# A change to a kernel

A Trainium2 kernel in raw Bass for eight cores. Each change is traced through the code before it is run; then its result is given, and at the end why.

## The inputs

From the reference program:

~~~python
kernel_name = 'mk_seq_postln_d1_jaxref_1024_f1c22a'
~~~

The reference program's inputs, by name, type and shape, before any split over the cores:

~~~text
L0_attn_src: float32 [2, 8192, 1024]
L0_attn_ln1_g: float32 [1024]
L0_attn_ln1_b: float32 [1024]
L0_attn_ln2_g: float32 [1024]
L0_attn_ln2_b: float32 [1024]
L0_attn_W1: float32 [1024, 4096]
L0_attn_b1: float32 [4096]
L0_attn_W2: float32 [4096, 1024]
L0_attn_b2: float32 [1024]
L0_ffn_Wg: float32 [8, 1024]
L0_ffn_bg: float32 [8]
L0_ffn_w1: float32 [8, 2048, 1024]
L0_ffn_w2: float32 [8, 1024, 1024]
~~~

## The kernel

This version passes the check below. Parts that the changes do not touch are left out, as marked.

~~~python
import numpy as np
import ml_dtypes
import concourse.bass as bass
import concourse.mybir as mybir
from concourse.bass_utils import run_bass_kernel_spmd
F32 = mybir.dt.float32
BF16 = mybir.dt.bfloat16
I32 = mybir.dt.int32
U32 = mybir.dt.uint32
AF = mybir.ActivationFunctionType
ALU = mybir.AluOpType
AX = mybir.AxisListType
NCORES = 8
T = 2048
HALO = 256
TH = T + 2 * HALO
D = 1024
DC = 8
H = 16
S = 8192
DFF = 4096
NHC = DFF // 128
NT = T // 128
NKT = TH // 128
NB = NT // 2
E = 8
MDFF = 2048
LN_EPS = 1e-5
CAP = 640
CT = CAP // 128
CH = CAP // 2
NSLOT = E * CAP
ROW = 1088
BIG = 4096.0
W_CT = 512
# ... lines 36 to 41 stand in the diff
    def __init__(self, nc, name):
        self.h = nc.alloc_semaphore(name)
        self.n = 0
    def inc(self, instr, k=1):
        instr.then_inc(self.h, k)
        self.n += k
        return (self.h, self.n)
    def now(self):
        return (self.h, self.n)
class Bump:
    def __init__(self, lo, hi):
        self.at, self.hi = lo, hi
    def take(self, nbytes):
        o = (self.at + 31) // 32 * 32
        self.at = o + nbytes
        assert self.at <= self.hi, (self.at, self.hi)
        return o
class Builder:
# ... lines 60 to 62 left out
        self.te, self.ve, self.se, self.sy, self.ge = nc.tensor, nc.vector, nc.scalar, nc.sync, nc.gpsimd
# ... lines 64 to 73 left out
    def wait(self, eng, *toks):
        for tok in toks:
            if tok is None:
                continue
            h, n = tok
            key = (eng.engine, id(h))
            if self.seen.get(key, 0) >= n:
                continue
            self.seen[key] = n
            eng.wait_ge(h, n)
    def dram(self):
# ... lines 85 to 87 left out
        self.d_srcTB = ext("srcTB", [NKT, 128, DC, 128])
        self.d_srcP = ext("srcP", [TH, D])
        self.d_w1 = ext("w1", [D, DFF])
        self.d_w2 = ext("w2", [DFF, D])
        self.d_b1T = ext("b1T", [128, NHC])
        self.d_rows = ext("rows", [5, D])
        self.d_bg = ext("bg", [1, E])
        self.d_wgT = ext("wgT", [D, E])
        self.d_mw1 = ext("mw1", [E, D, MDFF])
        self.d_mw2 = ext("mw2", [E, D, D])
        self.d_ident = ext("identm", [128, 128], BF16)
        self.d_tri = ext("tri", [128, 2, 128], BF16)
        self.d_sut = ext("sut", [128, 128], BF16)
        self.d_vones = ext("vones", [128, NKT], BF16)
        self.d_misc = ext("misc", [128, 48])
# ... lines 103 to 108 stand in the diff
        def at(name, shape, dt, off):
            return nc.alloc_sbuf_tensor_at(name, shape, dt, offset=off).ap()
# ... lines 111 to 114 left out
        self.IDENT = con("ident_s", [128, 128], BF16)
        self.TRI = con("tri_s", [128, 2, 128], BF16)
        self.SUT = con("sut_s", [128, 128], BF16)
        self.ONESB = con("onesb_s", [128, 128], BF16)
        self.WG = con("wg_s", [128, DC, E], F32)
        self.WGC = con("wgc_s", [128, DC, 2 * E], BF16)
        self.BG = con("bg_s", [128, E], F32)
        self.B1T = con("b1t_s", [128, NHC], F32)
        self.MISC = con("misc_s", [128, 48], F32)
        self.VONES = con("vones_s", [128, NKT], BF16)
# ... lines 125 to 132 left out
        self.BASEC = con("basec_s", [128, E], F32)
# ... lines 134 to 158 left out
        W2O = W1O + 65536
        RO = W2O + 65536
        self.W1 = at("w1_s", [128, DC, DFF], BF16, W1O)
        self.W2 = at("w2_s", [128, NHC, D], BF16, W2O)
        nb = Bump(RO, SBUF_END)
        u01 = nb.take(2 * 4096)
        g1o = nb.take(4096)
# ... lines 166 to 181 stand in the diff
                  at("u2", [128, D], F32, u23), at("u3", [128, D], F32, u23 + 4096)]
# ... lines 183 to 194 stand in the diff
        self.W2E = [at(f"w2e{k}", [128, DC, D], BF16, W2O + 16384 * k) for k in range(2)]
        w = Bump(W2O + 32768, W2O + 65536)
        self.XT = [at(f"xt{k}", [128, DC, CAP], BF16, w.take(DC * CAP * 2)) for k in range(2)]
# ... lines 198 to 212 left out
        self.PS = nc.alloc_psum_tensor("ps", [128, 8, 512], F32).ap()
        self.PSB = self.PS.bitcast(BF16)
    def sems(self):
# ... lines 216 to 224 stand in the diff
        self.cG1 = Ctr(nc, "c_g1")
# ... lines 226 to 229 left out
        self.cXI = Ctr(nc, "c_xi")
        self.cSC = [Ctr(nc, f"c_sc{k}") for k in range(2)]
        self.cE1 = [Ctr(nc, f"c_e1{k}") for k in range(2)]
        self.cE2 = [Ctr(nc, f"c_e2{k}") for k in range(2)]
        self.cXG = [Ctr(nc, f"c_xg{k}") for k in range(2)]
        self.cGA = [Ctr(nc, f"c_ga{k}") for k in range(8)]
        self.cGS = [Ctr(nc, f"c_gs{k}") for k in range(8)]
        self.cOS = [Ctr(nc, f"c_os{k}") for k in range(3)]
    def preload_set(self, name):
        from concourse.hw_specs import get_activation_tables
        names = list(get_activation_tables(self.nc.m.arch).keys())
        self.se.add_instruction(mybir.InstLoadActFuncSet(
            name=self.nc.get_next_instruction_name(), act_func_set_id=names.index(name),
            ins=[], outs=[]))
    def stats(self, k, src):
        ve, sV = self.ve, self.sV
        ve.bn_stats(self.ST[k][:, 0:6], src[:, 0:512])
        self.wait(ve, sV.inc(ve.bn_stats(self.ST[k][:, 6:12], src[:, 512:1024])))
        self.wait(ve, sV.inc(ve.bn_aggr(self.MV[k], self.ST[k])))
        return sV.inc(ve.tensor_scalar_add(self.VE[k], self.MV[k][:, 1:2], LN_EPS))
# ... lines 250 to 318 stand in the diff
        t = self.sT.inc(te.matmul(self.PS[:, 0, :], self.SRCB[0:64, 2, 0, :], self.SRCB[0:64, 0:4, 0, :],
# ... lines 320 to 330 left out
        self.v_negm = self.sV.inc(ve.tensor_scalar(self.NEGM, self.PS[:, 1, 0:1], -1.0, 24.0, ALU.mult, ALU.add))
    def attention(self):
        te, ve, se, sy, ge = self.te, self.ve, self.se, self.sy, self.ge
        sT, sV, sS = self.sT, self.sV, self.sS
        PS, ES = self.PS, self.ES
        NU = NT * 8
        t_qk, t_pv, s_ex, v_mk, v_ev = {}, {}, {}, {}, {}
        self.wait(se, self.v_negm)
        self.wait(te, self.v_negm)
        tri = self.TRI.unsqueeze(1).broadcast_to([128, 2, 2, 128])
        def qk(n):
            i, hp = divmod(n, 8)
            b0 = 3 * (n % 2)
            if hp == 0:
                self.wait(te, *(self.k_tok[i + j] for j in range(5)))
# ... lines 346 to 359 left out
        def ex(n):
            b0 = 3 * (n % 2)
            self.wait(se, t_qk[n])
# ... lines 363 to 374 left out
        def pv(n):
# ... lines 376 to 378 left out
            if hp == 0:
                self.wait(te, *(self.vt_tok[i + j] for j in range(5)))
            if hp % 3 == 0 and g >= 2:
                self.wait(te, v_ev[g - 2])
            self.wait(te, v_mk[n])
            mm = None
            for hf in range(2):
                c0 = 65 * (2 * (hp % 3) + hf)
                for j in range(5):
                    mm = te.matmul(PS[:, bank, c0:c0 + 65],
                                   ES[:, n % 4, 640 * hf + 128 * j:640 * hf + 128 * j + 128],
# ... lines 390 to 395 stand in the diff
                return
            g = group(n)
            bank, k = 6 + g % 2, g % 2
            h0 = 6 * (hp // 3)
            nh = 6 if hp != 7 else 4
            p = PS[:, bank, 0:65 * nh].rearrange("p (h c) -> p h c", c=65)
            self.wait(ve, t_pv[n])
            self.wait(ve, sV.inc(ve.reciprocal(self.RD[k][:, 0:nh], p[:, :, 64])))
# ... lines 404 to 419 stand in the diff
                ex(n)
# ... lines 421 to 424 left out
            if 0 <= n - 4 < NU:
# ... lines 426 to 436 stand in the diff
    def load_u(self, t, *free):
        sy = self.sy
        self.wait(sy, self.ys_tok[t], *free)
        self.u_tok[t] = self.cU[t % 4].inc(sy.dma_start(out=self.U[t % 4], in_=self.d_y[128 * t:128 * t + 128, :]), 16)
    def load_sb(self, t, *free):
        sy, ge = self.sy, self.ge
        self.wait(sy, *free)
        self.sbl_tok[t] = self.cSB[t % 2].inc(
            sy.dma_start(out=self.SB[t % 2], in_=self.d_srcP[HALO + 128 * t:HALO + 128 * t + 128, :]), 16)
    def add_sb(self, t):
        ge = self.ge
        self.wait(ge, self.sbl_tok[t], self.g2_tok)
        self.p_sb[t] = self.sP.inc(ge.tensor_add(self.SB[t % 2], self.SB[t % 2], self.B2L))
    def prep_stats(self, t):
        self.wait(self.ve, self.u_tok[t])
        k = t % 2
        self.p_r1[t] = self.rstd(k, self.stats(k, self.U[t % 4]))
    def prep_affine(self, t):
        ve, se, ge, sV = self.ve, self.se, self.ge, self.sV
        k, u = t % 2, self.U[t % 4]
        self.wait(ve, self.g1_tok)
# ... lines 458 to 469 stand in the diff
        mm = None
# ... lines 471 to 474 left out
    def prep_ut(self, t, *free):
        se = self.se
        self.t_ut[t] = self.transpose8(self.UBF, self.s_ub[t])
        self.wait(se, self.t_ut[t], *free)
        c = 128 * (t % 2)
        self.x_bank3 = self.s_ut[t] = self.sS.inc(
            se.copy(self.UT[:, :, c:c + 128], self.PSB[:, 3, :].rearrange("p (c n) -> p c n", c=DC)))
    def post(self, t):
# ... lines 483 to 489 stand in the diff
        self.wait(ve, sV.inc(ve.scalar_tensor_tensor(u, u, self.MV[k][:, 0:1], self.G2, ALU.subtract, ALU.mult)))
        self.wait(ve, p, self.p_sb[t])
        self.v_sb[t] = sV.inc(ve.scalar_tensor_tensor(u, u, self.RS[k], self.SB[t % 2], ALU.mult, ALU.add))
        self.wait(ve, self.v_sb[t])
        p = self.rstd(k, self.stats(k, u))
        self.wait(ve, p)
# ... lines 496 to 516 stand in the diff
            se.copy(self.HT, self.PSB[:, 3, :].rearrange("p (c n) -> p c n", c=DC)))
    def gate_lo(self, t):
        te, se = self.te, self.se
        self.wait(te, self.s_ht[t], self.v_cum.get(t - 1))
        mm = None
        for dc in range(DC):
            mm = te.matmul(self.PS[:, 2, 0:16], self.HT[:, dc, :], self.WGC[:, dc, :], start=(dc == 0), stop=False)
        t_h = self.sT.inc(mm)
        self.t_lo[t] = tok = self.transpose8(self.LO, self.v_lo[t])
        self.wait(se, tok, t_h)
        self.x_bank3 = self.s_lt[t] = self.sS.inc(
            se.copy(self.HT, self.PSB[:, 3, :].rearrange("p (c n) -> p c n", c=DC)))
    def gate_mm(self, t):
        te, ve, se, sV = self.te, self.ve, self.se, self.sV
        g, PS = self.G, self.PS
        self.wait(te, self.s_lt[t])
        mm = None
        for dc in range(DC):
            mm = te.matmul(PS[:, 2, 0:8], self.HT[:, dc, :], self.WGC[:, dc, 0:8], start=False, stop=(dc == DC - 1))
        self.t_glo[t] = self.sT.inc(mm)
        w = lambda ins: self.wait(ve, sV.inc(ins))
        iota = self.MISC[:, 0:16].rearrange("p (a e) -> p a e", a=2)
        self.wait(ve, self.t_glo[t])
# ... lines 540 to 546 left out
        w(ve.max_index(g["ix"], g["srt"], g["lg"]))
# ... lines 548 to 563 stand in the diff
        self.wait(ve, s_ex)
        w(ve.tensor_scalar_add(g["df"], g["ex"], 1.0))
        w(ve.reciprocal(g["w"][:, 0:1], g["df"]))
        w(ve.tensor_mul(g["w"][:, 1:2], g["ex"], g["w"][:, 0:1]))
# ... lines 568 to 580 stand in the diff
                out=self.d_xg, out_offset=bass.IndirectOffsetOnAxis(ap=self.SI[t % 2][:, a:a + 1], axis=0),
                in_=hii, in_offset=None, bounds_check=self.r_slot, oob_is_err=False), 16)
# ... lines 583 to 627 stand in the diff
                bank = n % 2
# ... lines 629 to 634 left out
                t1 = sT.inc(mm)
# ... lines 636 to 697 stand in the diff
        v_fl = sV.inc(ve.tensor_scalar(self.FLAG, g["df"], float(CAP), None, ALU.is_gt))
# ... lines 699 to 701 left out
        with nc.If(over > 0):
            saved = dict(self.seen)
            self.dense()
# ... lines 705 to 728 stand in the diff
                out=self.XGI[e % 2],
# ... lines 730 to 738 left out
        na = nb = 0
        def transposes(e, t):
# ... lines 741 to 743 left out
            bank = 4 + 2 * r
# ... lines 745 to 747 left out
            if t == 0 and e >= 2:
                self.wait(te, t_w1[e - 2])
            mm = None
            for dc in range(DC):
# ... lines 752 to 760 stand in the diff
        for t in range(CT):
            transposes(0, t)
        s_sg, v_a = {}, {}
# ... lines 764 to 771 stand in the diff
                self.wait(ge, p0, xg_tok[e])
                if e >= 1:
                    self.wait(ge, *(gs_tok[CT * (e - 1) + x] for x in range(CT)))
                if gi >= 8:
                    self.wait(ge, gs_tok[gi - 8], v_o[gi - 8])
                ga_tok[gi] = self.cGA[sl].inc(ge.indirect_dma_start(
# ... lines 778 to 783 stand in the diff
                ra, rb = na % 2, nb % 2
# ... lines 785 to 807 left out
                if j == 0 and e >= 1:
                    self.wait(ve, t_w2[e - 1, CT - 1])
                v_a[n] = sV.inc(ve.tensor_mul(self.AB[:, j, :].rearrange("p (x n) -> p x n", x=2),
                                              self.SG[n % 2].rearrange("p (x n) -> p x n", x=2),
# ... lines 812 to 817 stand in the diff
                sl = gi % 8
# ... lines 819 to 832 left out
                self.wait(ve, t_w2[e, t], ga_tok[gi])
# ... lines 834 to 844 left out
                def finish(gi=gi, sl=sl, q=q, p_r=p_r, k=k, t=t, e=e):
                    o = gi % 3
                    self.wait(ve, p_r, os_tok.get(gi - 3))
# ... lines 848 to 850 left out
                    os_tok[gi] = self.cOS[o].inc(ge.indirect_dma_start(
# ... lines 852 to 862 stand in the diff
            self.wait(ge, c.now())
        for c in self.cGS:
            self.wait(ge, c.now())
    def dense(self):
        nc = self.nc
        te, ve, se, sy, ge = self.te, self.ve, self.se, self.sy, self.ge
        fT, fV, fS, fP = (Ctr(nc, "f_" + x) for x in "tvsp")
        fD, fO = Ctr(nc, "f_d"), Ctr(nc, "f_o")
        PS, PSB = self.PS, self.PSB
        end_b = (self.t_f1end, self.t_f2end, self.v_cum[NT - 1], self.s_lt[NT - 1],
                 *(self.sc_tok[t] for t in (NT - 2, NT - 1)),
# ... lines 874 to 879 stand in the diff
# ... lines 880 to 882 left out
            self.wait(ge, fD.now())
            d_x = fD.inc(ge.dma_start(out=self.FY, in_=rows), 16)
            self.wait(te, d_x)
            for t in range(4):
                if t:
                    self.wait(te, fS.now())
# ... lines 889 to 895 left out
            self.wait(te, fS.now())
# ... lines 897 to 933 left out
            for t in range(4):
# ... lines 935 to 942 left out
                self.wait(sy, v_end)
                o_tok = fO.inc(sy.dma_start(out=self.d_out[512 * c + 128 * t:512 * c + 128 * t + 128, :], in_=self.FO), 16)
        self.wait(sy, o_tok)
# ... lines 946 to 950 left out
def make_inputs(core, X):
    bf = ml_dtypes.bfloat16
    b, t0 = core // 4, 2048 * (core % 4)
    src = np.asarray(X["L0_attn_src"][b], np.float32)
    pad = np.zeros((TH, D), np.float32)
    lo, hi = max(0, t0 - HALO), min(S, t0 + T + HALO)
# ... lines 957 to 961 left out
    q = np.arange(128)[None, :]
# ... lines 963 to 968 stand in the diff
# ... lines 969 to 995 left out
~~~

## The check

Each version is built for the chip and then run in the instruction-level simulator with its race detector on. The run must end, and the outputs must be finite and agree with the reference within bounds. A version can fail by a data race, a semaphore race, a deadlock, NaN or inf, wrong values, a read of memory that it has not written, or a refusal by the build. The simulator fills memory that was never written with NaN and refuses most reads of bytes that still belong to an earlier tile.

## Change 1, to the kernel above

~~~diff
--- before.py
+++ after.py
@@ -36,6 +36,7 @@
 W_F = 520
 W_S = 528
 W_T = 536
+PRE = (0, 1, 2, 4, 6)
 SBUF_BASE = 16512
 SBUF_END = 229376 - 64
 class Ctr:
@@ -103,6 +104,8 @@
         self.d_out = nc.dram_tensor("out", [T, D], F32, kind="ExternalOutput").ap()
         self.d_y = nc.dram_tensor("y_d", [T, D], F32, kind="Internal").ap()
         self.d_acc = nc.dram_tensor("acc_d", [T, D], F32, kind="Internal").ap()
+        self.d_pw1 = nc.dram_tensor("pw1_d", [len(PRE), 128, DC, MDFF], BF16, kind="Internal").ap()
+        self.d_pw2 = nc.dram_tensor("pw2_d", [len(PRE), 128, DC, D], BF16, kind="Internal").ap()
         self.d_xg = nc.dram_tensor("xg_d", [NSLOT, ROW // 2], I32, kind="Internal").ap()
     def sbuf(self):
         nc = self.nc
@@ -166,16 +169,17 @@
         b1o = nb.take(4096)
         self.G1 = at("g1_s", [128, D], F32, g1o)
         self.B1 = at("b1_s", [128, D], F32, b1o)
+        self.UBF = at("ubf", [128, D], BF16, nb.take(2048))
         RA = nb.at
         a = Bump(RA, SBUF_END)
         self.SRCB = at("srcb", [128, 7, DC, 128], BF16, a.take(7 * 2048))
         self.VTOK = at("vtok", [128, 7, H, 65], BF16, a.take(7 * 2080))
-        self.VST = at("vst", [128, 2, D], BF16, a.take(2 * 2048))
-        self.ES = at("es", [128, 4, 1280], BF16, a.take(4 * 2560))
-        self.Y = at("ya", [128, 3, D], F32, a.take(3 * 4096))
-        self.TMP = at("tmpa", [128, 2, 384], F32, a.take(2 * 1536))
-        self.ONESF = at("onesf_s", [1, 128], F32, W2O)
-        self.IDENTF = at("identf_s", [128, 128], F32, W2O + 512)
+        self.SF = at("sf", [128, 6, D], F32, a.take(6 * 4096))
+        x = Bump(W2O + 49152, W2O + 65536)
+        self.ES = at("es", [128, 4, 1280], BF16, x.take(4 * 2560))
+        self.TMP = at("tmpa", [128, 2, 384], F32, x.take(2 * 1536))
+        self.ONESF = at("onesf_s", [1, 128], F32, x.take(512))
+        self.IDENTF = at("identf_s", [128, 128], F32, x.take(512))
         b = Bump(RA, SBUF_END)
         u23 = b.take(2 * 4096)
         self.U = [at("u0", [128, D], F32, u01), at("u1", [128, D], F32, u01 + 4096),
@@ -183,12 +187,12 @@
         self.HQ = at("hq", [128, NHC, 256], BF16, b.take(16384))
         self.UT = at("ut", [128, DC, 256], BF16, b.take(4096))
         self.G2 = at("g2_s", [128, D], F32, b.take(4096))
-        self.B2 = at("b2_s", [128, D], F32, b.take(4096))
+        self.B2F = at("b2f_s", [3, D], F32, u23 + 4096)
+        self.B2R = at("b2r_s", [3, D], BF16, b.take(2048))
         self.B2L = at("b2l_s", [128, D], F32, b.take(4096))
         self.SB = [at(f"sb{k}", [128, D], F32, b.take(4096)) for k in range(2)]
         self.HII = [at(f"hi{k}", [128, ROW // 2], I32, b.take(ROW * 2)) for k in range(2)]
         self.HI = [x.bitcast(BF16) for x in self.HII]
-        self.UBF = at("ubf", [128, D], BF16, b.take(2048))
         self.LO = at("lo", [128, D], BF16, b.take(2048))
         self.HT = at("ht", [128, DC, 128], BF16, b.take(2048))
         self.W1E = [at(f"w1e{k}", [128, DC, MDFF], BF16, W1O + 32768 * k) for k in range(2)]
@@ -216,9 +220,11 @@
         nc = self.nc
         self.sT, self.sV, self.sS, self.sP = (Ctr(nc, "s_" + x) for x in "tvsp")
         self.cC = Ctr(nc, "c_const")
+        self.cI = Ctr(nc, "c_ident")
+        self.cB2 = Ctr(nc, "c_b2")
+        self.cPW = [Ctr(nc, f"c_pw{k}") for k in range(len(PRE))]
+        self.cSF = [Ctr(nc, f"c_sf{k}") for k in range(6)]
         self.cK = [Ctr(nc, f"c_k{k}") for k in range(7)]
-        self.cV = [Ctr(nc, f"c_v{k}") for k in range(2)]
-        self.cYL = [Ctr(nc, f"c_yl{k}") for k in range(3)]
         self.cYS = [Ctr(nc, f"c_ys{k}") for k in range(3)]
         self.cW1 = Ctr(nc, "c_w1")
         self.cW2 = Ctr(nc, "c_w2")
@@ -250,69 +256,54 @@
     def rstd(self, k, v_ve):
         self.wait(self.ge, v_ve)
         return self.sP.inc(self.ge.tensor_tensor(self.RS[k], self.VE[k], self.MH, ALU.pow))
-    def load_key_tile(self, kt, *free):
+    def load_key(self, kt, *free):
         ge = self.ge
         self.wait(ge, *free)
         self.k_tok[kt] = self.cK[kt % 7].inc(ge.dma_start(out=self.SRCB[:, kt % 7], in_=self.d_srcTB[kt]), 16)
-        if kt >= 2:
-            self.wait(ge, self.vt_tok[kt - 2])
-        self.vs_tok[kt] = self.cV[kt % 2].inc(
-            ge.dma_start(out=self.VST[:, kt % 2], in_=self.d_srcP[128 * kt:128 * kt + 128, :]), 16)
-    def build_v(self, kt):
+    def load_sf(self, kt, *free):
+        sy = self.sy
+        self.wait(sy, *free)
+        self.sf_tok[kt] = self.cSF[kt % 6].inc(
+            sy.dma_start(out=self.SF[:, kt % 6], in_=self.d_srcP[128 * kt:128 * kt + 128, :]), 16)
+    def build_v(self, kt, *free):
         ge, sl = self.ge, kt % 7
-        self.wait(ge, self.vs_tok[kt], self.v_const)
+        self.wait(ge, *free)
+        self.wait(ge, self.sf_tok[kt], self.v_const)
         ge.tensor_copy(self.VTOK[:, sl, :, 64:65], self.VONES[:, kt:kt + 1].unsqueeze(1).broadcast_to([128, H, 1]))
         self.vt_tok[kt] = self.sP.inc(ge.tensor_copy(
-            self.VTOK[:, sl, :, 0:64], self.VST[:, kt % 2].rearrange("p (h d) -> p h d", h=H)))
+            self.VTOK[:, sl, :, 0:64], self.SF[:, kt % 6].rearrange("p (h d) -> p h d", h=H)))
     def load_w(self, i):
         if i < 8:
             r = self.d_w1.rearrange("(c p) n -> p c n", p=128)
             self.w1_tok = self.cW1.inc(self.ge.dma_start(out=self.W1[:, i, :], in_=r[:, i, :]), 16)
         else:
             j = 4 * (i - 8)
-            if i == 8:
-                self.wait(self.ge, self.v_negm)
             r = self.d_w2.rearrange("(c p) n -> p c n", p=128)
             self.w2_tok = self.cW2.inc(self.ge.dma_start(out=self.W2[:, j:j + 4, :], in_=r[:, j:j + 4, :]), 16)
-    def load_y(self, i, *free):
-        self.wait(self.sy, *free)
-        self.y_tok[i] = self.cYL[i % 3].inc(self.sy.dma_start(
-            out=self.Y[:, i % 3], in_=self.d_srcP[HALO + 128 * i:HALO + 128 * i + 128, :]), 16)
     def prologue(self):
         te, ve, se, sy, ge = self.te, self.ve, self.se, self.sy, self.ge
-        self.k_tok, self.vs_tok, self.vt_tok, self.y_tok = {}, {}, {}, {}
-        c = self.cC
-        for out, in_ in ((self.IDENT, self.d_ident), (self.VONES, self.d_vones), (self.TRI, self.d_tri),
-                         (self.SUT, self.d_sut), (self.B1T, self.d_b1T), (self.MISC, self.d_misc),
-                         (self.WG, self.d_wgT.rearrange("(c p) e -> p c e", p=128)),
-                         (self.BG, self.d_bg.broadcast_to([128, E]))):
-            self.v_const = c.inc(sy.dma_start(out=out, in_=in_), 16)
-        for i in range(3):
-            self.load_y(i)
-        self.cG1.inc(sy.dma_start(out=self.G1, in_=self.d_rows[0:1, :].broadcast_to([128, D])), 16)
-        self.g1_tok = self.cG1.inc(sy.dma_start(out=self.B1, in_=self.d_rows[1:2, :].broadcast_to([128, D])), 16)
+        self.k_tok, self.sf_tok, self.vt_tok = {}, {}, {}
         for kt in (2, 0, 1, 3, 4):
-            self.k_tok[kt] = self.cK[kt].inc(ge.dma_start(out=self.SRCB[:, kt], in_=self.d_srcTB[kt]), 16)
-        for kt in range(5):
-            if kt >= 2:
-                self.wait(ge, self.vt_tok[kt - 2])
-            self.vs_tok[kt] = self.cV[kt % 2].inc(
-                ge.dma_start(out=self.VST[:, kt % 2], in_=self.d_srcP[128 * kt:128 * kt + 128, :]), 16)
-            if kt >= 1:
-                self.build_v(kt - 1)
-        self.build_v(4)
-        self.load_key_tile(5)
-        self.load_key_tile(6)
+            self.load_key(kt)
+        v_ident = self.cI.inc(sy.dma_start(out=self.IDENT, in_=self.d_ident), 16)
+        self.cC.inc(sy.dma_start(out=self.VONES, in_=self.d_vones), 16)
+        self.v_const = self.cC.inc(sy.dma_start(out=self.TRI, in_=self.d_tri), 16)
+        for kt in range(6):
+            self.load_sf(kt)
+        for kt in range(3):
+            self.build_v(kt)
+        self.load_key(5)
+        for kt in range(3, 5):
+            self.build_v(kt)
+        self.load_key(6)
+        for kt in (6, 7):
+            self.load_sf(kt, self.vt_tok[kt - 6])
         ve.memset(self.ONESF, 1.0)
         ve.memset(self.ONESB, 1.0)
         ve.memset(self.MH, -0.5)
         ve.memzero(self.CZ)
         ve.memset(self.CO, 1.0)
-        self.wait(ve, self.v_const)
-        ve.tensor_copy(self.BASEC, self.MISC[:, 24:32])
-        self.wait(ve, self.sV.inc(ve.tensor_copy(self.WGC[:, :, 0:E], self.WG)))
-        self.sV.inc(ve.scalar_tensor_tensor(self.WGC[:, :, E:2 * E], self.WGC[:, :, 0:E], -1.0, self.WG,
-                                            ALU.mult, ALU.add))
+        self.wait(ve, v_ident)
         v_id = self.sV.inc(ve.tensor_copy(self.IDENTF, self.IDENT))
         self.preload_set("exp_and_others")
         self.wait(te, *(self.k_tok[k] for k in (0, 1, 2, 3)))
@@ -390,6 +381,13 @@
                                    self.VTOK[:, (i + j) % 7, 2 * hp + hf, :],
                                    start=(j == 0), stop=(j == 4))
             t_pv[n] = sT.inc(mm)
+        def load_consts():
+            for out, in_ in ((self.SUT, self.d_sut), (self.B1T, self.d_b1T), (self.MISC, self.d_misc),
+                             (self.WG, self.d_wgT.rearrange("(c p) e -> p c e", p=128)),
+                             (self.BG, self.d_bg.broadcast_to([128, E]))):
+                self.c2_tok = self.cG1.inc(sy.dma_start(out=out, in_=in_), 16)
+            self.cG1.inc(sy.dma_start(out=self.G1, in_=self.d_rows[0:1, :].broadcast_to([128, D])), 16)
+            self.g1_tok = self.cG1.inc(sy.dma_start(out=self.B1, in_=self.d_rows[1:2, :].broadcast_to([128, D])), 16)
         def evict(n):
             i, hp = divmod(n, 8)
             if hp not in (2, 5, 7):
@@ -404,16 +402,21 @@
             tmp = self.TMP[:, k, 0:64 * nh].rearrange("p (h c) -> p h c", c=64)
             v_ev[g] = sV.inc(ve.tensor_mul(tmp, p[:, :, 0:64],
                                            self.RD[k][:, 0:nh].unsqueeze(2).broadcast_to([128, nh, 64])))
-            self.wait(ve, v_ev[g], self.y_tok[i])
-            y = self.Y[:, i % 3, 64 * h0:64 * (h0 + nh)]
+            self.wait(ve, v_ev[g], self.sf_tok[i + 2], self.vt_tok[i + 2])
+            y = self.SF[:, (i + 2) % 6, 64 * h0:64 * (h0 + nh)]
             v = sV.inc(ve.tensor_add(y, y, self.TMP[:, k, 0:64 * nh]))
             if hp == 7:
                 self.wait(sy, v)
                 self.ys_tok[i] = self.cYS[i % 3].inc(
-                    sy.dma_start(out=self.d_y[128 * i:128 * i + 128, :], in_=self.Y[:, i % 3]), 16)
-                if i + 3 < NT:
-                    self.load_y(i + 3, self.ys_tok[i])
+                    sy.dma_start(out=self.d_y[128 * i:128 * i + 128, :], in_=self.SF[:, (i + 2) % 6]), 16)
+                if i == 0:
+                    load_consts()
+                if i + 8 < NKT:
+                    self.load_sf(i + 8, self.ys_tok[i])
+                if i in (3, 4):
+                    self.load_u(i - 3)
         self.ys_tok = {}
+        self.u_tok, self.p_r1, self.v_u = {}, {}, {}
         for n in range(NU + 4):
             if n < NU:
                 qk(n)
@@ -426,11 +429,19 @@
                 evict(n - 4)
             if n % 8 == 3 and n < NU:
                 i = n // 8
-                self.load_w(i)
                 if i + 5 < NKT:
-                    self.build_v(i + 5)
+                    self.build_v(i + 5, t_pv[8 * (i - 1) - 1] if i >= 2 else None)
                 if i >= 1 and i + 6 < NKT:
-                    self.load_key_tile(i + 6, t_pv[8 * i - 1])
+                    self.load_key(i + 6, t_qk[8 * i - 1])
+                if i < 12:
+                    self.load_w(i)
+                elif i >= 14:
+                    self.load_w(i - 2)
+            if n == NU - 12:
+                self.prep_stats(0)
+                self.prep_stats(1)
+            if n in (NU - 8, NU - 4):
+                self.prep_affine((n - NU + 8) // 4)
         self.t_attn = t_pv[NU - 1]
         self.s_attn = s_ex[NU - 1]
         self.v_attn = sV.now()
@@ -458,12 +469,10 @@
         self.wait(ve, sV.inc(ve.scalar_tensor_tensor(u, u, self.MV[k][:, 0:1], self.G1, ALU.subtract, ALU.mult)))
         self.wait(ve, self.p_r1[t])
         self.v_u[t] = sV.inc(ve.scalar_tensor_tensor(u, u, self.RS[k], self.B1, ALU.mult, ALU.add))
+    def prep_cast(self, t):
+        se = self.se
         self.wait(se, self.v_u[t], self.t_ut.get(t - 1))
-        self.s_ub[t] = self.sS.inc(se.copy(self.UBF, u))
-    def prep_res(self, t):
-        ge = self.ge
-        self.wait(ge, self.s_ub[t], self.g2_tok)
-        self.p_ur[t] = self.sP.inc(ge.tensor_add(self.U[t % 4], self.U[t % 4], self.B2))
+        self.s_ub[t] = self.sS.inc(se.copy(self.UBF, self.U[t % 4]))
     def transpose8(self, src, *toks):
         te = self.te
         self.wait(te, *toks, self.x_bank3)
@@ -483,7 +492,7 @@
         ve, se, sy, sV = self.ve, self.se, self.sy, self.sV
         k, u = 2 + t % 2, self.U[t % 4]
         b = 4 + 2 * (t % 2)
-        self.wait(ve, self.t_f2[t], self.p_ur[t])
+        self.wait(ve, self.t_f2[t], self.s_ub[t])
         self.v_f2[t] = sV.inc(ve.tensor_add(u, u, self.PS[:, b:b + 2, :].rearrange("p b n -> p (b n)")))
         self.wait(ve, self.v_f2[t])
         p = self.rstd(k, self.stats(k, u))
@@ -496,21 +505,19 @@
         self.v_x1[t] = sV.inc(ve.tensor_scalar(u, u, self.MV[k][:, 0:1], self.RS[k], ALU.subtract, ALU.mult))
         self.wait(sy, self.v_x1[t])
         self.ac_tok[t] = self.cAC[t % 4].inc(sy.dma_start(out=self.d_acc[128 * t:128 * t + 128, :], in_=u), 16)
-        self.wait(se, self.v_x1[t], self.sc_tok.get(t - 2), self.xi_tok)
-        self.s_hi[t] = self.sS.inc(se.copy(self.HI[t % 2][:, 0:D], u))
-        if t % 2 == 0:
-            self.low(t)
         if t + 2 < NT:
             self.load_sb(t + 2, self.v_sb[t])
             self.add_sb(t + 2)
+    def hi_cast(self, t):
+        se = self.se
+        self.wait(se, self.v_x1[t], self.sc_tok.get(t - 2), self.xi_tok if t % 2 else None)
+        self.s_hi[t] = self.sS.inc(se.copy(self.HI[t % 2][:, 0:D], self.U[t % 4]))
     def low(self, t):
         ve = self.ve
         self.wait(ve, self.s_hi[t], self.t_lo.get(t - 1))
         self.v_lo[t] = self.sV.inc(ve.tensor_sub(self.LO, self.U[t % 4], self.HI[t % 2][:, 0:D]))
     def gate_hi(self, t):
         se = self.se
-        if t % 2:
-            self.low(t)
         tok = self.transpose8(self.HI[t % 2], self.s_hi[t])
         self.wait(se, tok, self.t_glo.get(t - 1))
         self.x_bank3 = self.s_ht[t] = self.sS.inc(
@@ -548,16 +555,12 @@
         w(ve.tensor_copy(g["ixf"], g["ix"][:, 0:2]))
         w(ve.tensor_tensor(g["oh"], iota, g["ixf"].unsqueeze(2).broadcast_to([128, 2, E]), ALU.is_equal))
         v_ind = sV.inc(ve.tensor_add(g["ind"], g["oh"][:, 0, :], g["oh"][:, 1, :]))
-        self.wait(te, v_ind)
-        te.matmul(PS[:, 2, 16:24], self.SUT, g["ind"], start=True, stop=True)
-        t_c = self.sT.inc(te.matmul(PS[:, 2, 24:32], self.ONESB, g["ind"], start=False, stop=True,
-                                    skip_group_check=True))
         sV.inc(ve.tensor_tensor(g["mm"][:, 0:1], g["ixf"][:, 0:1], g["ixf"][:, 1:2], ALU.min))
         w(ve.tensor_tensor(g["mm"][:, 1:2], g["ixf"][:, 0:1], g["ixf"][:, 1:2], ALU.max))
         w(ve.tensor_tensor(g["ohm"], iota, g["mm"].unsqueeze(2).broadcast_to([128, 2, E]), ALU.is_equal))
         hii = self.HII[t % 2]
         hif = hii.bitcast(F32)
-        self.wait(ve, self.sc_tok.get(t - 2), self.xi_tok)
+        self.wait(ve, self.sc_tok.get(t - 2), self.xi_tok if t % 2 else self.v_hi0)
         sV.inc(ve.tensor_scalar(hii[:, W_F:W_F + 16].rearrange("p (a e) -> p a e", a=2), g["ohm"],
                                 self.MISC[:, 32 + t:33 + t], BIG, ALU.mult, ALU.add))
         sV.inc(ve.tensor_scalar(hii[:, W_T:W_T + 1], self.MISC[:, 32 + t:33 + t], BIG, None, ALU.add))
@@ -568,13 +571,22 @@
         w(ve.tensor_mul(g["ow"], g["oh"], g["w"].unsqueeze(2).broadcast_to([128, 2, E])))
         w(ve.tensor_add(self.CTALL[:, t, :], g["ow"][:, 0, :], g["ow"][:, 1, :]))
         sV.inc(ve.tensor_copy(hif[:, W_CT:W_CT + 8], self.CTALL[:, t, :]))
+        self.v_ind[t] = v_ind
+    def gate_cnt(self, t):
+        te, ve, ge, sV = self.te, self.ve, self.ge, self.sV
+        g, PS = self.G, self.PS
+        hii = self.HII[t % 2]
+        w = lambda ins: self.wait(ve, sV.inc(ins))
+        self.wait(te, self.v_ind[t])
+        te.matmul(PS[:, 2, 16:24], self.SUT, g["ind"], start=True, stop=True)
+        t_c = self.sT.inc(te.matmul(PS[:, 2, 24:32], self.ONESB, g["ind"], start=False, stop=True,
+                                    skip_group_check=True))
         self.wait(ve, t_c)
         w(ve.tensor_add(g["sl"], PS[:, 2, 16:24], self.BASEC))
         self.v_cum[t] = sV.inc(ve.tensor_add(self.BASEC, PS[:, 2, 24:32], self.BASEC))
         w(ve.tensor_mul(g["so"], g["oh"], g["sl"].unsqueeze(1).broadcast_to([128, 2, E])))
         w(ve.tensor_reduce(g["sf"], g["so"], AX.X, ALU.add))
         v_si = sV.inc(ve.tensor_copy(self.SI[t % 2], g["sf"]))
-        ge = self.ge
         self.wait(ge, v_si, self.s_hi[t], self.xi_tok)
         for a in range(2):
             self.sc_tok[t] = self.cSC[t % 2].inc(ge.indirect_dma_start(
@@ -583,45 +595,62 @@
     def ffn(self):
         te, ve, se, sy, ge = self.te, self.ve, self.se, self.sy, self.ge
         sT, sV, sS = self.sT, self.sV, self.sS
-        self.u_tok, self.sbl_tok, self.p_sb, self.p_r1, self.v_u, self.s_ub = {}, {}, {}, {}, {}, {}
-        self.p_ur, self.t_ut, self.s_ut, self.t_f2, self.v_f2, self.v_sb = {}, {}, {}, {}, {}, {}
-        self.v_x1, self.ac_tok, self.s_hi, self.v_lo, self.t_lo, self.s_ht = {}, {}, {}, {}, {}, {}
-        self.s_lt, self.t_glo, self.v_cum, self.sc_tok = {}, {}, {}, {}
+        self.sbl_tok, self.p_sb, self.s_ub, self.t_ut, self.s_ut, self.t_f2 = {}, {}, {}, {}, {}, {}
+        self.v_f2, self.v_sb, self.v_x1, self.ac_tok, self.s_hi, self.v_lo = {}, {}, {}, {}, {}, {}
+        self.t_lo, self.s_ht, self.s_lt, self.t_glo, self.v_ind, self.v_cum, self.sc_tok = {}, {}, {}, {}, {}, {}, {}
         self.x_bank3 = None
         after_a = (self.t_attn, self.s_attn, self.v_attn)
-        self.load_u(0)
-        self.load_u(1)
-        self.wait(sy, *after_a, *(self.ys_tok[i] for i in range(NT - 3, NT)))
-        for o, r in ((self.G2, 2), (self.B2L, 3), (self.B2, 4)):
+        last_ys = tuple(self.ys_tok[i] for i in range(NT - 6, NT))
+        for e in (te, se, sy, ge):
+            self.wait(e, *after_a)
+        for e in (ve, sy):
+            self.wait(e, *after_a, *last_ys)
+        self.load_w(14)
+        self.load_w(15)
+        self.cB2.inc(sy.dma_start(out=self.B2F, in_=self.d_rows[4:5, :].broadcast_to([3, D])), 16)
+        for o, r in ((self.G2, 2), (self.B2L, 3)):
             self.g2_tok = self.cG2.inc(sy.dma_start(out=o, in_=self.d_rows[r:r + 1, :].broadcast_to([128, D])), 16)
+        self.load_u(2)
         self.load_sb(0)
         self.load_sb(1)
-        self.wait(ve, *after_a, self.ys_tok[NT - 1], self.ys_tok[NT - 2], self.ys_tok[NT - 3])
-        hi1 = self.HII[1]
-        ve.memset(self.HII[0], 0)
-        sV.inc(ve.memset(hi1[:, 0:W_F], 0))
-        v_in = sV.inc(ve.memset(hi1[:, W_F:ROW // 2], int(BIG)))
-        self.xi_tok = None
-        self.wait(sy, v_in)
-        self.xi_tok = self.cXI.inc(sy.dma_start(
+        for t in (0, 1):
+            self.prep_cast(t)
+            self.prep_ut(t)
+        sV.inc(ve.memset(self.HII[0], 0))
+        self.v_hi0 = sV.now()
+        sV.inc(ve.memset(self.HII[1][:, 0:W_F], 0))
+        v_in = sV.inc(ve.memset(self.HII[1][:, W_F:ROW // 2], int(BIG)))
+        self.wait(ve, self.c2_tok)
+        ve.tensor_copy(self.BASEC, self.MISC[:, 24:32])
+        self.wait(ve, sV.inc(ve.tensor_copy(self.WGC[:, :, 0:E], self.WG)))
+        sV.inc(ve.scalar_tensor_tensor(self.WGC[:, :, E:2 * E], self.WGC[:, :, 0:E], -1.0, self.WG,
+                                       ALU.mult, ALU.add))
+        lo = self.LO[0:3, :]
+        self.wait(ve, self.cB2.now())
+        for k in range(3):
+            self.wait(ve, sV.inc(ve.tensor_copy(lo, self.B2F)))
+            m = self.MISC[0:3, 16 + k:17 + k]
+            if k == 0:
+                sV.inc(ve.tensor_scalar(self.B2R, lo, m, None, ALU.mult))
+            else:
+                sV.inc(ve.scalar_tensor_tensor(self.B2R, lo, m, self.B2R, ALU.mult, ALU.add))
+            self.wait(ve, sV.inc(ve.tensor_sub(self.B2F, self.B2F, lo)))
+        v_b2 = sV.now()
+        self.load_u(3, v_b2)
+        self.wait(se, v_in)
+        self.xi_tok = self.cXI.inc(se.dma_start(
             out=self.d_xg.rearrange("(t p) c -> p t c", p=128),
             in_=self.HII[1].unsqueeze(1).broadcast_to([128, NSLOT // 128, ROW // 2])), 16)
-        self.load_u(2)
-        self.load_u(3)
-        self.wait(se, *after_a)
-        self.wait(ge, *after_a)
-        for t in (0, 1):
-            self.prep_stats(t)
-        for t in (0, 1):
-            self.prep_affine(t)
-            self.prep_ut(t)
-            self.prep_res(t)
-            self.add_sb(t)
+        self.add_sb(0)
+        self.add_sb(1)
         self.wait(te, self.w1_tok)
+        precast = self.precast_list()
         s_h = {}
-        t_f1end = None
         for b in range(NB):
             ta, tb = 2 * b, 2 * b + 1
+            pa, pb = ta - 2, tb - 2
+            na, nb = ta + 2, tb + 2
+            more = b + 1 < NB
             self.wait(te, self.s_ut[ta], self.s_ut[tb])
             for hc in range(NHC):
                 n = b * NHC + hc
@@ -636,62 +665,117 @@
                 self.wait(se, t1)
                 s_h[n] = sS.inc(se.activation(self.HQ[:, hc, :], self.PS[:, bank, 0:256], AF.Relu,
                                               bias=self.B1T[:, hc:hc + 1]))
-                t_f1end = t1
+                self.t_f1end = t1
                 if b > 0:
                     if hc == 0:
-                        self.post(tb - 2)
+                        self.post(pb)
                     if hc == 1:
-                        self.gate_hi(ta - 2)
+                        self.gate_hi(pa)
                     if hc == 4:
-                        self.gate_lo(ta - 2)
+                        self.gate_lo(pa)
                     if hc == 7:
-                        self.gate_mm(ta - 2)
-                    if hc == 16:
-                        self.gate_hi(tb - 2)
-                    if hc == 19:
-                        self.gate_lo(tb - 2)
-                    if hc == 22:
-                        self.gate_mm(tb - 2)
-                if b + 1 < NB and hc == 24:
+                        self.gate_mm(pa)
+                    if hc == 12:
+                        self.gate_cnt(pa)
+                        self.hi_cast(pb)
+                        self.low(pb)
+                    if hc == 14:
+                        self.gate_hi(pb)
+                    if hc == 17:
+                        self.gate_lo(pb)
+                    if hc == 20:
+                        self.gate_mm(pb)
+                    if hc == 24:
+                        self.gate_cnt(pb)
+                    if hc == 4 and precast:
+                        precast.pop(0)()
+                if more and hc == 15:
                     if b > 0:
-                        self.load_u(ta + 2, self.ac_tok[ta - 2], self.s_hi[ta - 2], self.v_lo[ta - 2])
-                        self.load_u(tb + 2, self.ac_tok[tb - 2], self.s_hi[tb - 2], self.v_lo[tb - 2])
-                    self.prep_stats(ta + 2)
-                    self.prep_stats(tb + 2)
-                    self.prep_affine(ta + 2)
-            self.wait(te, self.w2_tok)
+                        self.load_u(na, self.ac_tok[pa], self.s_hi[pa], self.v_lo[pa])
+                        self.load_u(nb, self.ac_tok[pb], self.s_hi[pb], self.v_lo[pb])
+                if more and hc == 21:
+                    self.prep_stats(na)
+                    self.prep_affine(na)
+                if more and hc == 26:
+                    self.prep_stats(nb)
+                    self.prep_affine(nb)
+            self.wait(te, self.w2_tok, v_b2)
             for k, t in enumerate((ta, tb)):
                 if t >= 2:
                     self.wait(te, self.v_f2[t - 2])
+                if k == 1:
+                    self.post(ta)
+                for hf in range(2):
+                    te.matmul(self.PS[:, 4 + 2 * k + hf, :], self.ONESB[0:3, :], self.B2R[:, 512 * hf:512 * hf + 512],
+                              start=True, stop=False)
                 mm = None
                 for hc in range(NHC):
                     self.wait(te, s_h[b * NHC + hc])
                     for hf in range(2):
                         mm = te.matmul(self.PS[:, 4 + 2 * k + hf, :], self.HQ[:, hc, 128 * k:128 * k + 128],
-                                       self.W2[:, hc, 512 * hf:512 * hf + 512], start=(hc == 0), stop=(hc == NHC - 1))
-                    if b + 1 < NB and hc == 10:
-                        if k == 0:
-                            self.prep_ut(ta + 2, t_f1end)
-                            self.prep_res(ta + 2)
-                            self.prep_affine(tb + 2)
-                        else:
-                            self.prep_ut(tb + 2)
-                            self.prep_res(tb + 2)
+                                       self.W2[:, hc, 512 * hf:512 * hf + 512], start=False, stop=(hc == NHC - 1))
+                    if hc == 7:
+                        self.t_f2q = [sT.inc(mm)]
+                    if hc == 15:
+                        self.t_f2q.append(sT.inc(mm))
+                    if more and k == 0:
+                        if hc == 2:
+                            self.prep_cast(na)
+                        if hc == 8:
+                            self.prep_ut(na, self.t_f1end)
+                        if hc == 16:
+                            self.prep_cast(nb)
+                        if hc == 22:
+                            self.prep_ut(nb)
+                    if k == 1:
+                        if hc == 4 and precast:
+                            precast.pop(0)()
+                        if hc == 22:
+                            self.hi_cast(ta)
+                            self.low(ta)
+                        if not more and hc == 25:
+                            self.gate_hi(ta)
+                        if not more and hc == 28:
+                            self.gate_lo(ta)
                 self.t_f2[t] = sT.inc(mm)
-                if k == 0:
-                    self.post(ta)
-        self.post(NT - 1)
-        for t in (NT - 2, NT - 1):
-            self.gate_hi(t)
-            self.gate_lo(t)
-            self.gate_mm(t)
-        self.t_f1end, self.t_f2end = t_f1end, self.t_f2[NT - 1]
+        while precast:
+            precast.pop(0)()
+        ta, tb = NT - 2, NT - 1
+        self.post(tb)
+        self.gate_mm(ta)
+        self.gate_cnt(ta)
+        self.hi_cast(tb)
+        self.low(tb)
+        self.gate_hi(tb)
+        self.gate_lo(tb)
+        self.gate_mm(tb)
+        self.gate_cnt(tb)
+        self.t_f2end = self.t_f2[NT - 1]
+    def precast_list(self):
+        ge = self.ge
+        def part(x, w, lo, hi):
+            def go():
+                src, dst = ((self.d_mw1, self.d_pw1), (self.d_mw2, self.d_pw2))[w]
+                self.pw_tok[x] = self.cPW[x].inc(ge.dma_start(
+                    out=dst[x][:, lo:hi, :],
+                    in_=src[PRE[x]].rearrange("(c p) n -> p c n", p=128)[:, lo:hi, :]), 16)
+            return go
+        self.pw_tok = {}
+        out = []
+        for x in range(len(PRE)):
+            out += [part(x, 0, 0, 4), part(x, 0, 4, 8), part(x, 1, 0, 8)]
+        return out
     def moe_entry(self):
         nc = self.nc
         te, ve, se, sy, ge = self.te, self.ve, self.se, self.sy, self.ge
         sV = self.sV
         g = self.G
         self.preload_set("silu_and_others")
+        self.e1_tok, self.e2_tok = {}, {}
+        for e in (0, 1):
+            self.load_w1e(e, self.t_f1end)
+        for e in (0, 1):
+            self.load_w2e(e, self.t_f2q[e])
         self.wait(ve, sV.now())
         self.wait(ve, sV.inc(ve.tensor_sub(g["sl"], self.BASEC, self.MISC[:, 24:32])))
         self.wait(ve, sV.inc(ve.tensor_reduce(g["df"], g["sl"], AX.X, ALU.max)))
@@ -705,24 +789,37 @@
             self.seen = saved
         with nc.Else():
             self.sparse()
-    def load_expert(self, e, *free):
-        ge, k = self.ge, e % 2
-        self.wait(ge, *free)
-        self.e1_tok[e] = self.cE1[k].inc(
-            ge.dma_start(out=self.W1E[k], in_=self.d_mw1[e].rearrange("(c p) n -> p c n", p=128)), 16)
-        self.e2_tok[e] = self.cE2[k].inc(
-            ge.dma_start(out=self.W2E[k], in_=self.d_mw2[e].rearrange("(c p) n -> p c n", p=128)), 16)
+    def load_w1e(self, e, *free):
+        if e in PRE:
+            self.wait(self.sy, self.pw_tok[PRE.index(e)], *free)
+            self.e1_tok[e] = self.cE1[e % 2].inc(
+                self.sy.dma_start(out=self.W1E[e % 2], in_=self.d_pw1[PRE.index(e)]), 16)
+            return []
+        def part(c):
+            def go():
+                self.wait(self.ge, *free)
+                self.e1_tok[e] = self.cE1[e % 2].inc(self.ge.dma_start(
+                    out=self.W1E[e % 2][:, c:c + 2, :],
+                    in_=self.d_mw1[e].rearrange("(c p) n -> p c n", p=128)[:, c:c + 2, :]), 16)
+            return go
+        return [part(c) for c in (0, 2, 4, 6)]
+    def load_w2e(self, e, *free):
+        if e in PRE:
+            self.wait(self.sy, self.pw_tok[PRE.index(e)], *free)
+            self.e2_tok[e] = self.cE2[e % 2].inc(
+                self.sy.dma_start(out=self.W2E[e % 2], in_=self.d_pw2[PRE.index(e)]), 16)
+            return
+        self.wait(self.ge, *free)
+        self.e2_tok[e] = self.cE2[e % 2].inc(self.ge.dma_start(
+            out=self.W2E[e % 2], in_=self.d_mw2[e].rearrange("(c p) n -> p c n", p=128)), 16)
     def sparse(self):
         te, ve, se, sy, ge = self.te, self.ve, self.se, self.sy, self.ge
         sT, sV, sS, sP = self.sT, self.sV, self.sS, self.sP
         PS, PSB = self.PS, self.PSB
-        self.e1_tok, self.e2_tok = {}, {}
         xg_tok, ga_tok, gs_tok, os_tok = {}, {}, {}, {}
         t_xt, s_xt, t_w1, t_w2, v_y, v_o = {}, {}, {}, {}, {}, {}
         end_b = (self.t_f2end, self.v_cum[NT - 1], self.s_lt[NT - 1], self.sc_tok[NT - 1], self.sc_tok[NT - 2],
                  *(self.ac_tok[t] for t in range(NT - 4, NT)))
-        self.load_expert(0, self.t_f1end, self.t_f2end)
-        self.load_expert(1)
         def load_xg(e, *free):
             self.wait(sy, *free)
             xg_tok[e] = self.cXG[e % 2].inc(sy.dma_start(
@@ -752,9 +849,13 @@
                 mm = te.matmul(PSB[:, bank, 128 * dc:128 * dc + 128], self.XGS[e % 2][:, t, 128 * dc:128 * dc + 128],
                                self.IDENT, is_transpose=True, start=True, stop=True)
             t_xt[e, t] = sT.inc(mm)
-            self.wait(se, t_xt[e, t])
-            s_xt[e, t] = sS.inc(se.copy(self.XT[e % 2][:, :, 128 * t:128 * t + 128],
-                                        PSB[:, bank, :].rearrange("p (c n) -> p c n", c=DC)))
+            xt, src = self.XT[e % 2][:, :, 128 * t:128 * t + 128], PSB[:, bank, :].rearrange("p (c n) -> p c n", c=DC)
+            if e == 0 and t % 2:
+                self.wait(ve, t_xt[e, t])
+                s_xt[e, t] = sV.inc(ve.tensor_copy(xt, src))
+            else:
+                self.wait(se, t_xt[e, t])
+                s_xt[e, t] = sS.inc(se.copy(xt, src))
             ring_b[r] = [s_xt[e, t]]
         self.wait(se, *end_b)
         self.wait(ve, *end_b)
@@ -764,8 +865,6 @@
         pend = []
         for e in range(E):
             k = e % 2
-            if e >= 1 and e + 1 < E:
-                self.load_expert(e + 1, t_w1[e - 1], t_w2[e - 1, CT - 1])
             for t in range(CT):
                 gi = CT * e + t
                 sl = gi % 8
@@ -778,6 +877,8 @@
                     out=self.GA[sl], out_offset=None, in_=self.d_acc,
                     in_offset=bass.IndirectOffsetOnAxis(ap=self.XGI[k][:, t, W_T:W_T + 1], axis=0),
                     bounds_check=self.r_tok, oob_is_err=False), 16)
+            if e >= 1 and e + 1 < E and e + 1 not in PRE:
+                self.load_w2e(e + 1, t_w2[e - 1, CT - 1])
             self.wait(te, self.e1_tok[e], *(s_xt[e, t] for t in range(CT)))
             for j in range(DC):
                 n = DC * e + j
@@ -812,6 +913,7 @@
                                               PS[:, bb:bb + 2, 0:CH]))
                 ring_b[rb] = [v_a[n]]
             t_w1[e] = sT.now()
+            parts = self.load_w1e(e + 2, t_w1[e]) if e + 2 < E else []
             self.wait(te, self.e2_tok[e])
             for t in range(CT):
                 gi = CT * e + t
@@ -852,11 +954,15 @@
                         out=self.d_out, out_offset=bass.IndirectOffsetOnAxis(ap=self.XGI[k][:, t, W_S + e:W_S + e + 1], axis=0),
                         in_=self.OS[o], in_offset=None, bounds_check=self.r_tok, oob_is_err=False), 16)
                 pend.append(finish)
+                if parts:
+                    parts.pop(0)()
                 if len(pend) > 1:
                     pend.pop(0)()
             while pend:
                 pend.pop(0)()
             if e + 2 < E:
+                if e + 2 in PRE:
+                    self.load_w2e(e + 2, t_w2[e, CT - 1])
                 load_xg(e + 2, t_xt[e, CT - 1], v_y[CT * e + CT - 1],
                         *(gs_tok[CT * e + t] for t in range(CT)), *(os_tok[CT * e + t] for t in range(CT)))
         for c in self.cOS:
@@ -874,6 +980,7 @@
                  *(self.ac_tok[t] for t in range(NT - 4, NT)))
         for eng in (te, ve, se, sy, ge):
             self.wait(eng, *end_b)
+        self.wait(ge, *self.e1_tok.values(), *self.e2_tok.values())
         W1E, W2E = self.W1E[0], self.W2E[0]
         o_tok = t_end = v_end = None
         for c in range(4):
@@ -963,6 +1070,7 @@
     tri = np.stack([(k >= q), (k <= q)], axis=1).astype(np.float32).astype(bf)
     misc = np.zeros((128, 48), np.float32)
     misc[:, 0:16] = np.tile(np.arange(8), 2)[None, :]
+    misc[0:3, 16:19] = np.eye(3)
     misc[:, 24:32] = (np.arange(8) * CAP)[None, :]
     misc[:, 32:48] = np.arange(16)[None, :] * 128 + np.arange(128)[:, None] - BIG
     f = lambda n: np.asarray(X[n], np.float32)
~~~

### Trace

1. Hunks in the diff's order.
- `PRE`, `d_pw1`, `d_pw2`: DRAM copies of expert weights in BF16.
- Layout: `UBF` moves before `RA`; `SF` (6 slots) replaces `VST` and `Y`; `ES`, `TMP`, `ONESF`, `IDENTF` move to `W2O+49152`; `B2` becomes `B2F` (over `U[3]`) and `B2R`.
- Semaphores: `cI`, `cB2`, `cPW`, `cSF` are new; `cV`, `cYL` go; `cYS` keeps three.
- Prologue: fewer constants, and `ve` waits for `v_ident` instead of `v_const`.
- Attention: residual added in `SF`; constants, `load_u(0)` and `load_u(1)` move in; key and V reload waits change.
- FFN: bias by matmul, `gate_cnt` split off, `prep_cast`, `hi_cast`, precast DMAs.
- MoE: weights on `sy` for `PRE`, on `ge` otherwise, W1 there in four parts. Dense: an added wait. `misc[0:3, 16:19]` is an identity.

2. Space. Past `RA`, a = 14336+14560+24576 = 53472. b = 8192+16384+4096+4096+2048+4096+8192+4352+2048+2048 = 55552. The old b was 59648 from an `RA` 2048 lower, so the end drops by 2048. The x region takes 10240+3072+1024 = 14336 of 16384.

3. Does a W2 load overwrite `ES`? Row block hc sits at 2048·hc, so 49152 is hc 24. Attention issues `load_w(0..13)`, reaching hc 23. `load_w(14)` and `load_w(15)` follow the `after_a` wait on `ge`. Disjoint.

4. Ring `SF`. Slots 0..5 first hold kt 0..5, and kt 6, 7 wait for `vt_tok[0]`, `vt_tok[1]`. Tile i uses kt i+2, slot (i+2)%6, and `load_sf(i + 8, self.ys_tok[i])` refills that slot. In-place addition waits for `vt_tok[i + 2]`, so V is built first. The last refills are kt 18 and 19, at i = 10 and 11.

5. `VTOK`: `build_v(i+5)` overwrites kt i-2, last read by tile i-2, and `t_pv[8 * (i - 1) - 1]` is that tile's last unit. `SRCB`: `load_key(i+6)` overwrites kt i-1, and `t_qk[8 * i - 1]` closes it.

6. Removed wait: the prologue's `self.wait(ve, self.v_const)`. `TRI` is loaded on `cC`. The printed waits on `cC` are now only those of `ge` in `build_v`. Attention's mask results are called `v_mk`, and the function unpacks `sV` but not `sP`, so the mask is probably on `ve`. Its body and its waits are in lines left out. This stays an open risk and is not counted as proved.

7. Semaphore ring `cYS[i % 3]`. In the old code `load_y(i + 3, self.ys_tok[i])` made `sy` wait for stores 0..12, leaving 13, 14, 15 on three different semaphores. Now the only wait between stores is `if i + 8 < NKT`, with NKT = 20, so i = 0..11. Stores 12 and 15 both use `cYS[0]`. Stores 0, 3, 6, 9 bring it to 64, store 12 gives token 80, and store 15 gives token 96.

8. Does anything put store 12's completion before store 15's issue? At i = 12..15 `sy` does `self.wait(sy, v)`, a vector token for the residual addition, then issues the store. `load_u(0)` and `load_u(1)` were issued at i = 3, 4. `prep_stats` waits only for those loads. Nothing printed orders the two. Both go out on `sy`, but the Trainium skill's DMA page says completion is not FIFO per issuing engine, and that two DMAs in flight on one semaphore can let a wait pass before the first has landed.

9. Is the intermediate value waited for? `last_ys = tuple(self.ys_tok[i] for i in range(NT - 6, NT))` holds tokens 10..15. For `ve` and `sy`, `wait` walks them in order: `cYS[0]` ≥ 80 for token 12 is emitted, since neither engine has seen 80, and ≥ 96 for token 15 comes later. The wait for 80 can be met by increments of store 12 or of store 15. The following 96 makes the data safe, yet the wait for 80 is still ambiguous. This is a semaphore race.

10. Do other counters share this? `cG1` has seven DMAs; `c2_tok` is 80, but `prep_affine(0)` already made `ve` wait for `g1_tok` = 112, so the lower wait is dropped by `seen`. `cPW[x]` is waited for at its total of 48. `cE1` parts are waited for at the last token, with five tiles popping four parts. `cW2` is waited for at its final count.

11. Bias matmul: `B2F` is split into three BF16 pieces, each masked into its own row of `B2R`; ones over 3 partitions sum them. `te` waits for `v_b2`. Each bank opens with `start=True` there and the rest use `start=False`.

12. `gate_cnt`: the bank 2 start in `gate_lo(pb)` at hc 17 waits for `v_cum` of pa, produced at hc 12. `HT` reuse waits for `t_glo`. In the last block, `gate_lo(ta)` waits for `v_cum` of the tile before it, issued at hc 24.

13. Precast: 7 pops at FFN1 hc 4 plus 8 in FFN2 make 15 parts, all issued before `moe_entry`. Early `W2E[0]` and `W2E[1]` cover hc 0..7 and 8..15; `t_f2q` is incremented after hc 7 and 15 of the last tile. `W1E` waits for `t_f1end`. Dense waits for both sets of tokens.

14. Weighing. The `TRI` read may be unordered, which would be a data race met earlier, but its deciding lines are left out. The fault shown wholly in print is `cYS[0]`: stores 12 and 15 unordered and a wait for 80 between their totals. It does not depend on data. The forecast is a semaphore race, with the `TRI` read as the second candidate.

Verdict before the run: it fails with a semaphore race (chance of passing: 30 in 100).

### Result

The version failed with a data race.

~~~text
RaceCondition: Single-core race (core 0)
READ(tri_s_48) without proper synchronization with prior op WRITE(tri_s_48) that updates c_const to 32, but this READ only waited on c_const >= 0. The prior op is SDMA packets on HWDGE queue of SP (qSPDynamicHW) engines 0,1,2,3,4,5,6,7,8,9,10,11,12,13,14,15 (#2 on engine 0).
Prior Instruction I-164 :  SP DMACopy out=[dt.bfloat16@tri_s_48_set:[[256, 128], [1, 256]]] in=[dt.bfloat16@tri_set:[[256, 128], [1, 256]]] queue=qSPDynamicHW mode=Copy oob_is_err=True cce_op=AluOpType.bypass single_packet=False ant_dge_precooked=True  update:S[c_const]+=16
Current Instruction I-246 : DVE TensorTensor out=[dt.bfloat16@es_109_set:[[5120, 128], [640, 2], [512, 2], [1, 128]]] in=[dt.bfloat16@es_109_set:[[5120, 128], [640, 2], [512, 2], [1, 128]], dt.bfloat16@tri_s_48_set:[[256, 128], [0, 2], [1, 256]]] op=AluOpType.mult  update:S[s_v]++1
~~~

## Trying a fix

Step 6 named this: DVE's TensorTensor I-246 reads `tri_s_48` having waited for `c_const` >= 0, while SP's DMA I-164 takes it to 32, the total `v_const` holds. The removed prologue wait was the order. Steps 7 to 9's `cYS[0]` ambiguity is mended too.

~~~diff
--- before.py
+++ after.py
@@ -226,5 +226,5 @@
         self.cSF = [Ctr(nc, f"c_sf{k}") for k in range(6)]
         self.cK = [Ctr(nc, f"c_k{k}") for k in range(7)]
-        self.cYS = [Ctr(nc, f"c_ys{k}") for k in range(3)]
+        self.cYS = [Ctr(nc, f"c_ys{k}") for k in range(4)]
         self.cW1 = Ctr(nc, "c_w1")
         self.cW2 = Ctr(nc, "c_w2")
@@ -304,5 +304,5 @@
         ve.memzero(self.CZ)
         ve.memset(self.CO, 1.0)
-        self.wait(ve, v_ident)
+        self.wait(ve, v_ident, self.v_const)
         v_id = self.sV.inc(ve.tensor_copy(self.IDENTF, self.IDENT))
         self.preload_set("exp_and_others")
@@ -408,5 +408,5 @@
             if hp == 7:
                 self.wait(sy, v)
-                self.ys_tok[i] = self.cYS[i % 3].inc(
+                self.ys_tok[i] = self.cYS[i % 4].inc(
                     sy.dma_start(out=self.d_y[128 * i:128 * i + 128, :], in_=self.SF[:, (i + 2) % 6]), 16)
                 if i == 0:
~~~

`ve` now waits for both `cC` loads before any mask. Four `cYS` counters give stores 12 to 15 one each, and `sy` has waited for every earlier store before the next on its counter, so no total is ambiguous. One semaphore more is used, within reach unless left-out code holds many. The early stop may have hidden a fault in the FFN or MoE reordering; that is the main risk. Chance of passing: 66 in 100.

The patched version stopped with an error in the simulator.

~~~text
RuntimeError: Attempt to update semaphore #147 c_e11 in software dma but it must start at 0 and instead its value is 16
~~~

### A second try, on top of the first

The first fault, the `tri_s_48` read, no longer shows; a second one that it hid does. Semaphore `c_e11` is `cE1[1]`. The change moved the expert 1 load to `self.sy.dma_start`, a hardware-queue DMA that leaves it at 16. Expert 3 is not in `PRE`, so `load_w1e` issues its parts with `self.ge.dma_start` on the same `self.cE1[e % 2]`, and a software DMA demands a semaphore that starts at 0. `load_w2e` has the same slip: `cE2[1]` takes expert 1 from `sy` and expert 3 from `ge`. `cE1[0]` and `cE2[0]` serve experts 0, 2, 4 and 6, all in `PRE`. The repair has to give the `ge` loads of experts 3, 5 and 7 counters that no `sy` DMA touches, leaving each load on the engine the change chose.

~~~diff
--- before.py
+++ after.py
@@ -236,6 +236,6 @@
         self.cXI = Ctr(nc, "c_xi")
         self.cSC = [Ctr(nc, f"c_sc{k}") for k in range(2)]
-        self.cE1 = [Ctr(nc, f"c_e1{k}") for k in range(2)]
-        self.cE2 = [Ctr(nc, f"c_e2{k}") for k in range(2)]
+        self.cE1 = [Ctr(nc, f"c_e1{k}") for k in range(3)]
+        self.cE2 = [Ctr(nc, f"c_e2{k}") for k in range(3)]
         self.cXG = [Ctr(nc, f"c_xg{k}") for k in range(2)]
         self.cGA = [Ctr(nc, f"c_ga{k}") for k in range(8)]
@@ -799,5 +799,5 @@
             def go():
                 self.wait(self.ge, *free)
-                self.e1_tok[e] = self.cE1[e % 2].inc(self.ge.dma_start(
+                self.e1_tok[e] = self.cE1[2].inc(self.ge.dma_start(
                     out=self.W1E[e % 2][:, c:c + 2, :],
                     in_=self.d_mw1[e].rearrange("(c p) n -> p c n", p=128)[:, c:c + 2, :]), 16)
@@ -811,5 +811,5 @@
             return
         self.wait(self.ge, *free)
-        self.e2_tok[e] = self.cE2[e % 2].inc(self.ge.dma_start(
+        self.e2_tok[e] = self.cE2[2].inc(self.ge.dma_start(
             out=self.W2E[e % 2], in_=self.d_mw2[e].rearrange("(c p) n -> p c n", p=128)), 16)
     def sparse(self):
~~~

`cE1[2]` and `cE2[2]` are raised by `ge` alone and start at 0. Experts 3, 5 and 7 reach 64, 128 and 192 on the first, 16, 32 and 48 on the second. Each reload waits for `t_w1` or `t_w2` of the expert two before, after `te` waited for that load, so totals do not overlap. The other printed counters keep to one kind of queue. Two more semaphores are used. A late MoE fault or wrong values could still show. Chance of passing: 80 in 100.

The patched version passed the check.

The last run confirms that the whole patched version passes in the simulator; it was not run on a chip. The patch cures both reported faults and keeps every load on the engine that the change chose. It gives back one small part of the change: DVE again waits for `v_const` in the prologue, now the total of two loads, and does so before the `IDENTF` copy, earlier than its first mask needs. The fourth `cYS` counter and the separate `cE2[2]` were never tested alone, so no run shows that either was needed.

## Why change 1 failed

The old prologue ran `self.wait(ve, self.v_const)` before its `BASEC` copy, when `v_const` was the last of eight DMAs on `c_const`, value 128, so the wait also covered `TRI`. In the old code `load_expert` issued every expert load on `ge`, so no expert counter mixed two kinds of queue.

The rule for the first fault is in the Trainium skill's DMA page: only the full increment of a DMA's completion semaphore shows that its data has landed, and an earlier DMA's completion does not show a later one's. The `c_ident` wait therefore proves nothing about `TRI`. A chip could multiply `ES` by stale mask bytes. The DMA is issued early, so the timing may often be kind (not run), but nothing guarantees it.

The rule for the second fault is in the simulator's refusal, and the same page asks for a dedicated semaphore that is 0 at first DMA use. What a chip would do there was not run.

The trace in hindsight. Step 6 reached the place and then dropped it: "This stays an open risk and is not counted as proved." It treated a missing wait as possibly supplied by unseen lines. The printed code pointed the other way: the DVE wait was deleted, `tri = self.TRI...` is built in `attention`, `v_const` appears in no printed DVE wait, and attention's opening waits cover `se` and `te` only, both for `v_negm`. Step 14 then ranked a fault at the end of attention above one at its first units.

Steps 7 to 9 count correctly: stores 12 and 15 share `cYS[0]`, with totals 80 and 96, and nothing printed orders them. The wait for 80 does not count store 15's increment, which is ordered neither after that wait nor after the increments it counts. The first run stopped earlier and the patched version has four counters, so that race is likely but not run.

Step 10 checked the totals of `cE1` but not who raises them: `sy` for expert 1, `ge` for expert 3. The second run stopped on that. Recounting the space, ring and precast numbers found no error.

To carry over. When a change deletes a wait along with the instructions it stood before, list every later read on that engine which the wait also covered, and find for each a remaining order, such as a wait on that same DMA's semaphore, or a wait for an instruction that is itself ordered after such a wait. Rank a removed wait by where its first uncovered read executes. When a change moves some DMAs of a ring to another engine, check for each semaphore which kind of queue raises it, as well as its totals.
